# A change to a kernel

A Trainium2 kernel in Tile. Each change is traced through the code before it is run; then its result is given, and at the end why.

## The inputs

From the reference program:

~~~python
kernel_name = 'mk_gnn_preln_d1_gnn_r8_bad59f'
def setup_inputs(seed: int=0):
    np.random.seed(seed)
    _w = jnp.asarray
    def _rec_inputs():
        import jax
        import jax.numpy as jnp
        _gk = jax.random.key(seed)
        x = -0.0003713 + 1 * jax.random.normal(jax.random.fold_in(_gk, 1), (12500, 256), jnp.float32)
        src = jax.random.randint(jax.random.fold_in(_gk, 2), (200000,), 0, 12500, jnp.int32)
        dst = jnp.minimum((12500 * jax.random.uniform(jax.random.fold_in(_gk, 3), (200000,)) ** 2.0).astype(jnp.int32), 99999)
        _o = jnp.argsort(dst, stable=True)
        src = src[_o]
        dst = dst[_o]
        return (x, src, dst)
    x, src, dst = _rec_inputs()
    def _L0_gnn_setup():
        import jax, jax.numpy as jnp
        import numpy as np
        N, HID, HEADS = (6250, 256, 8)
        D = HID // HEADS
        E = 100000
        def _gnn_layer(x, edge_index, Wq, bq, Wk, bk, Wv, bv, Wskip, bskip, gamma, beta):
            n = x.shape[0]
            src, dst = (edge_index[0], edge_index[1])
            q = (x @ Wq + bq).reshape(n, HEADS, D)
            k = (x @ Wk + bk).reshape(n, HEADS, D)
            v = (x @ Wv + bv).reshape(n, HEADS, D)
            logits = jnp.einsum('ehd,ehd->eh', q[dst], k[src]) / jnp.sqrt(jnp.float32(D))
            seg_max = jax.ops.segment_max(logits, dst, num_segments=n)
            expv = jnp.exp(logits - seg_max[dst])
            denom = jax.ops.segment_sum(expv, dst, num_segments=n)
            attn = expv / denom[dst]
            agg = jax.ops.segment_sum(attn[:, :, None] * v[src], dst, num_segments=n)
            out = agg.reshape(n, HID) + (x @ Wskip + bskip)
            h = jax.nn.gelu(out, approximate=False)
            y = x + h
            mu = jnp.mean(y, axis=-1, keepdims=True)
            var = jnp.var(y, axis=-1, keepdims=True)
            return (y - mu) / jnp.sqrt(var + 1e-05) * gamma + beta
        key = jax.random.key(seed)
        ks = jax.random.split(key, 12)
        s = 0.02
        x = jax.random.normal(ks[0], (N, HID), dtype=jnp.float32)
        edge_index = jax.random.randint(ks[1], (2, E), 0, N, dtype=jnp.int64)
        Wq = jax.random.normal(ks[2], (HID, HID), dtype=jnp.float32) * s
        bq = jnp.zeros((HID,), dtype=jnp.float32)
        Wk = jax.random.normal(ks[3], (HID, HID), dtype=jnp.float32) * s
        bk = jnp.zeros((HID,), dtype=jnp.float32)
        Wv = jax.random.normal(ks[4], (HID, HID), dtype=jnp.float32) * s
        bv = jnp.zeros((HID,), dtype=jnp.float32)
        Wskip = jax.random.normal(ks[5], (HID, HID), dtype=jnp.float32) * s
        bskip = jnp.zeros((HID,), dtype=jnp.float32)
        gamma = jnp.ones((HID,), dtype=jnp.float32)
        beta = jnp.zeros((HID,), dtype=jnp.float32)
        return {'x': x, 'edge_index': edge_index, 'Wq': Wq, 'bq': bq, 'Wk': Wk, 'bk': bk, 'Wv': Wv, 'bv': bv, 'Wskip': Wskip, 'bskip': bskip, 'gamma': gamma, 'beta': beta}
    _L0_gnn_all = _L0_gnn_setup()
    _L0_gnn_in = {k: v for k, v in _L0_gnn_all.items() if k in ('Wq', 'bq', 'Wk', 'bk', 'Wv', 'bv', 'Wskip', 'bskip', 'gamma', 'beta')}
    del _L0_gnn_all
    return {'x': x, 'src': src, 'dst': dst, 'L0_gnn_Wq': _L0_gnn_in['Wq'], 'L0_gnn_bq': _L0_gnn_in['bq'], 'L0_gnn_Wk': _L0_gnn_in['Wk'], 'L0_gnn_bk': _L0_gnn_in['bk'], 'L0_gnn_Wv': _L0_gnn_in['Wv'], 'L0_gnn_bv': _L0_gnn_in['bv'], 'L0_gnn_Wskip': _L0_gnn_in['Wskip'], 'L0_gnn_bskip': _L0_gnn_in['bskip'], 'L0_gnn_gamma': _L0_gnn_in['gamma'], 'L0_gnn_beta': _L0_gnn_in['beta']}
~~~

## The kernel

This version passes the check below. Parts that the changes do not touch are left out, as marked.

~~~python
import math
from contextlib import ExitStack
import concourse.bass as bass
import concourse.tile as tile
from concourse import mybir
from concourse._compat import with_exitstack
from concourse.bass import ds
from concourse.masks import make_identity
F32 = mybir.dt.float32
BF16 = mybir.dt.bfloat16
I32 = mybir.dt.int32
AF = mybir.ActivationFunctionType
# ... lines 13 to 15 left out
PSUM = bass.MemoryType.PSUM
DRAM = bass.MemoryType.DRAM
P = 128
HEADS = 8
BIG = 1.0e38
OFF = 1 << 20
EPS = 1e-5
S = 8
K = 3
CH = K * P
WN = 64
NARROW = {0: 0, 2: 32, 1: 64, 3: 96}
WNN = 32
# ... lines 29 to 34 left out
def gnn_kernel(ctx: ExitStack, tc: tile.TileContext, x, src, dst, Wq, bq, Wk, bk, Wv, bv,
               Wskip, bskip, gamma, beta, out):
    nc = tc.nc
    N, HID = x.shape
    E = src.shape[0]
    D = HID // HEADS
    KC = HID // P
    SUMS = HEADS * (D + 1)
    KV = 2 * HID
    NBLK = N // P + 1
    NP = NBLK * P
    NB = next(n for n in (7, 6, 5, 4, 3, 2, 1) if NBLK % n == 0)
    assert HID % P == 0 and NP + P <= OFF and NBLK <= P and N > P
    dram = ctx.enter_context(tc.tile_pool(name="dram", bufs=1, space=DRAM))
# ... lines 49 to 51 left out
    st_tab = dram.tile([NP, 2], F32, name="st_tab")
# ... lines 53 to 64 left out
    def weights(t, w):
        nc.sync.dma_start(t, w.rearrange("(c p) n -> p c n", p=P))
# ... lines 67 to 69 left out
    def pieces(b3, b, scale):
        with tc.tile_pool(name="pcs", bufs=1) as pool:
# ... lines 72 to 93 left out
        ps = psum.tile([P, KC, P], F32, name="ps_t")
# ... lines 95 to 109 left out
    def project():
        last, products = None, []
        def behind(ins, other):
            tc.add_manual_dep(ins.ins, other.ins.name, mybir.DependencyInfo(
# ... lines 114 to 118 left out
        with tc.tile_pool(name="proj_c", bufs=1) as cpool, \
                tc.tile_pool(name="proj", bufs=2) as pool, \
                tc.tile_pool(name="proj_ps", bufs=2, space=PSUM) as psum:
# ... lines 122 to 143 left out
            for g, (b0, n) in enumerate(zip(starts, sizes)):
# ... lines 145 to 161 left out
                for b in range(n):
                    ins = nc.vector.bn_stats(st[:, b, :], xt[:, b, :])
# ... lines 164 to 171 left out
                last = nc.vector.scalar_tensor_tensor(nr[:, :, 0], mv[:, :, 0], -1.0, nr[:, :, 1],
# ... lines 173 to 178 left out
                for b in range(n):
                    hT = transposed(pool, psum, h[:, b, :])
                    ps_kv = psum.tile([P, 2 * HID], F32, name="ps_kv", bufs=4)
                    for c in range(KC):
                        ins = nc.tensor.matmul(ps_kv, hT[:, c, :], w_kv[:, c, :], start=c == 0,
# ... lines 184 to 190 left out
    def queries(q_tab):
        with tc.tile_pool(name="qry", bufs=2) as pool, \
                tc.tile_pool(name="qry_ps", bufs=2, space=PSUM) as psum:
# ... lines 194 to 205 left out
    def finish(pool, psum, n, xt, sums, weights, mr, b_s, o):
# ... lines 207 to 218 left out
            ps = psum.tile([P, HID], F32, name="ps_s")
# ... lines 220 to 225 left out
        rstd = pool.tile([P, n], F32, name="rstd2")
# ... lines 227 to 236 left out
    NST = -(-(LEN + LEN // 128) // (CH - 1))
    SLACK = NST * (CH - 1) - LEN
    NT = NP + P
    NSLOT = (NBLK + S - 1) // 2 * 2
    assert NSLOT <= P
    pl = ctx.enter_context(tc.tile_pool(name="plan", bufs=1))
# ... lines 243 to 245 left out
    slot_row = pl.tile([1, NSLOT // 2, 4], I32, name="slot_row")
# ... lines 247 to 250 left out
    with tc.tile_pool(name="pln", bufs=1) as pool, tc.tile_pool(name="pln_e", bufs=1) as ep, \
            tc.tile_pool(name="pln_ps", bufs=1, space=PSUM) as psum:
# ... lines 253 to 261 left out
    with branch.Else():
# ... lines 263 to 266 left out
        with tc.tile_pool(name="gfin", bufs=2) as pool, \
                tc.tile_pool(name="gfin_c", bufs=1) as cpool, \
                tc.tile_pool(name="gfin_ps", bufs=2, space=PSUM) as psum:
            b_s = cpool.tile([P, HID], F32, name="b_s")
            rows(b_s, bskip)
            for b0 in range(0, NBLK, NB):
                xt = pool.tile([P, NB, HID], F32, name="x_f")
                sums = pool.tile([P, NB, SUMS], F32, name="sums")
                mr = pool.tile([P, NB, 2], F32, name="mr_f")
# ... lines 276 to 298 left out
def load_edges(nc, pool, a, E, C, fill, name):
    t = pool.tile([P, C], I32, name=name)
    full, rest = divmod(E, C)
# ... lines 302 to 313 left out
def make_plan(tc, pool, ep, psum, src, dst, N, LEN, NST, SLACK, NT, dram, ident, flag, idx, d0_row,
              slot_row, e_tab, pen_tab, products):
    nc = tc.nc
    E = src.shape[0]
    STEP = CH - 1
    C = -(-max(E, (S - 1) * LEN + SLACK + STEP * NST + 1) // P)
# ... lines 320 to 346 left out
    last = pool.tile([NST, S], F32, name="last")
# ... lines 348 to 351 left out
    more = pool.tile([NST, S - 1], F32, name="more")
# ... lines 353 to 361 left out
    at = pool.tile([NST, S], F32, name="at_f")
# ... lines 363 to 370 left out
    for t, tab in ((dch, dst_p), (sch, src_p)):
# ... lines 372 to 377 left out
    for s in range(S):
        ps = psum.tile([P, K, NST], F32, name="ps_i")
        for j in range(K):
            ins = nc.tensor.transpose(ps[:, j, :], sf[:, s, j * P:(j + 1) * P],
# ... lines 382 to 394 left out
    turn = pool.tile([NST, S], F32, name="turn")
# ... lines 396 to 402 left out
    line = pool.tile([1, 2, S], F32, name="line")
# ... lines 404 to 410 left out
    for i, w in enumerate((WNN, WN)):
# ... lines 412 to 417 left out
    nc.vector.tensor_scalar(bad[:, 2, :S - 1], more[0:1, :], float(SLACK), None, op0=OP.is_ge)
    F = NST * S
# ... lines 420 to 434 left out
    nc.vector.tensor_scalar(full, done, float(P), None, op0=OP.is_ge)
# ... lines 436 to 443 left out
    one = pool.tile([1, F], F32, name="one", tag="ge_t")
    nc.vector.memset(one, 1.0)
    gvu = ep.tile([1, 3, F], F32, name="gvu", tag="hd")
    nc.vector.tensor_tensor_scan(gvu[:, 0], one, more_b, 0.0, op0=OP.mult, op1=OP.add)
# ... lines 448 to 483 left out
    nc.vector.tensor_scalar(k[:, 5:6], k[:, 3:4], 0.0, float(N - P), op0=OP.max, op1=OP.min)
    nc.vector.scalar_tensor_tensor(k[:, 6:7], k[:, 6:7], float(NT), k[:, 5:6], op0=OP.mult,
                                   op1=OP.add)
    ps = psum.tile([1, 3, P], F32, name="ps_w")
    for i in range(3):
        nc.tensor.transpose(ps[:, i, :], k[:, 5 + i:6 + i], ident)
    M = slot_row.shape[1] * 2
    for i in range(2):
        nc.vector.tensor_copy(slot_row[:, :, 2 * i:2 * i + 2],
                              ps[:, i, :M].rearrange("o (m b) -> o m b", b=2))
    due = pool.tile([1, M], I32, name="due")
    nc.gpsimd.iota(due, pattern=[[1, M // 2], [0, 2]], base=0, channel_multiplier=0)
    nc.vector.tensor_scalar(due, due, FIN_RATE, None, op0=OP.mult)
    nc.vector.tensor_scalar(due, due, 5, None, op0=OP.arith_shift_right)
    late = pool.tile([1, 2, M], F32, name="late")
    nc.vector.tensor_copy(late[:, 0], due)
# ... lines 500 to 502 left out
    slot = pool.tile([NST, CH], F32, name="slot_n")
    nc.gpsimd.iota(slot, pattern=[[1, CH]], base=0, channel_multiplier=0,
                   allow_small_or_imprecise_dtypes=True)
# ... lines 506 to 514 left out
    for i, w in enumerate((WNN, WN)):
# ... lines 516 to 530 left out
    def row(r, make):
        t = pool.tile([NST, S, CH], BF16, name="row5", bufs=2)
        make(t)
        nc.sync.dma_start(e_tab[:, r * S:(r + 1) * S, :], t)
    row(5, lambda t: nc.vector.tensor_tensor(t, dl, turn[:, :, None].to_broadcast([NST, S, CH]),
                                             op=OP.is_equal))
    nc.vector.memset(df[:, :, CH:], 0.0)
    row(2, lambda t: nc.vector.tensor_copy(t, dl))
# ... lines 539 to 547 left out
    row(1, lambda t: nc.vector.tensor_copy(t, dl))
    row(0, lambda t: nc.vector.tensor_tensor(t, real[:, :, :CH], dl, op=OP.subtract))
    ps = psum.tile([2, P], F32, name="ps_w")
# ... lines 551 to 553 left out
    ps1 = psum.tile([1, 2], F32, name="ps_w")
# ... lines 555 to 563 left out
def make_near(tc, near, near_n):
    nc = tc.nc
    wide = S * WN
    with tc.tile_pool(name="near", bufs=1) as pool:
# ... lines 568 to 580 left out
        for out, cols in ((near, wide), (near_n, near_n.shape[1])):
# ... lines 582 to 584 left out
            if cols == wide:
                iota(n, [[0, S], [1, WN]])
                iota(grp, [[1, S], [0, WN]])
                for s, at in NARROW.items():
                    lo = s * WN + at % WN
                    rest = s * WN + (at + WNN) % WN
                    iota(n[:, lo:lo + WNN], [[1, WNN]])
                    nc.vector.memset(n[:, rest:rest + WNN], NOWHERE)
# ... lines 593 to 615 left out
            if cols < wide:
                ends = pool.tile([6 * S, 1], F32, name="near_e")
                nc.vector.tensor_sub(ends, pick[:, 3:4], pick[:, 5:6])
                for a, w in ((0, WNN), (P, WN)):
                    last = slice(a + w - 1, a + 4 * w, w)
                    nc.vector.tensor_scalar(out[:, last], grp[:, last], ends, None, op0=OP.mult)
def walk_streams(tc, N, HID, NST, ident, idx, d0_row, slot_row, near, near_n, e_tab, pen_tab, h_tab,
                 kv_tab, st_tab, table, x, out, w_q, w_s, one_row, b_q3, b_s3, gam, bet, eps):
    nc = tc.nc
    KV = kv_tab.shape[1]
    SUMS = HID + HEADS
    D = HID // HEADS
    SH = S * HEADS
    KC = HID // P
    NT = table.shape[1]
    NPAIR = slot_row.shape[1]
    tab = table.rearrange("s n d -> (s n) d")
    latest = {}
    def keep(ins):
        before = latest.get(ins.ins.engine)
        if before is not None:
            tc.add_manual_dep(ins.ins, before, mybir.DependencyInfo(
                mybir.DependencyClass.NoSync, mybir.DependencyReason.DATA), reason="kept order")
        latest[ins.ins.engine] = ins.ins.name
        return ins
    def loaded(a, most):
        return nc.values_load_multi_w_load_instructions(
            a, engines=[SP], min_val=0, max_val=most,
            skip_runtime_bounds_check_because=IN_RANGE)[1]
# ... lines 645 to 654 stand in the diff
                self.keep(nc.sync.dma_start(self.sums[:, b, :], tab[ds(row, P), :]))
# ... lines 656 to 662 stand in the diff
        def divisors(self):
            self.den = self.pool.tile([P, 2, HEADS], F32, name="den")
            self.keep(nc.vector.tensor_scalar(self.den, self.sums[:, :, :HEADS], 1e-30, None,
                                              op0=OP.max))
            self.keep(nc.vector.reciprocal(self.den, self.den))
        def turn(self):
            ps = self.ps_h()
            for b in range(2):
                for c in range(KC):
                    self.keep(nc.tensor.transpose(ps[:, b, c, :], self.h[:, b, c * P:(c + 1) * P],
                                                  ident))
# ... lines 674 to 680 stand in the diff
                self.den[:, :, :, None].to_broadcast([P, 2, HEADS, D])))
        def shift(self, engine):
            self.keep(engine.tensor_add(self.x, self.x,
                                        bet[:, None, :].to_broadcast([P, 2, HID])))
        def skip(self):
            self.ps = self.ps_o()
            self.keep(nc.tensor.matmul(self.ps, one_row, b_s3, start=True, stop=False,
                                       skip_group_check=True))
            for b in range(2):
                for c in range(KC):
                    self.keep(nc.tensor.matmul(self.ps[:, b, :], self.hT[:, b, c, :], w_s[:, c, :],
                                               start=False, stop=False, skip_group_check=True))
        def add(self):
            for b in range(2):
# ... lines 695 to 702 stand in the diff
            st = self.pool.tile([P, 2, 6], F32, name="st")
            self.mv = self.pool.tile([P, 2, 2], F32, name="mv")
            for b in range(2):
                self.keep(nc.vector.bn_stats(st[:, b, :], self.g[:, b, :]))
            for b in range(2):
                self.keep(nc.vector.bn_aggr(self.mv[:, b, :], st[:, b, :]))
            for b in range(2):
                self.keep(nc.vector.scalar_tensor_tensor(
                    self.g[:, b, :], self.g[:, b, :], self.mv[:, b, 0:1], gam, op0=OP.subtract,
                    op1=OP.mult))
        def root(self):
            self.rstd = self.pool.tile([P, 2], F32, name="rstd")
            self.keep(nc.scalar.activation(self.rstd, self.mv[:, :, 1], AF.Sqrt, bias=eps))
        def scale(self):
# ... lines 717 to 727 stand in the diff
            return es.enter_context(tc.tile_pool(name=name, bufs=bufs, **kw))
        one = pool_of("wk1", 1)
        gath = pool_of("gath", 5)
        early = pool_of("early", 3)
        hold = pool_of("hold", 2)
        hot = pool_of("hot", 2)
        work = pool_of("work", 2)
        fin = pool_of("fin", 2)
        qe_ps = pool_of("qe_ps", 2, space=PSUM)
        hot_ps = pool_of("hot_ps", 2, space=PSUM)
        xt_ps = pool_of("xt_ps", 1, space=PSUM)
        ag_ps = pool_of("ag_ps", 1, space=PSUM)
        ones = one.tile([P, 1], F32, name="ones")
        nc.vector.memset(ones, 1.0)
        low0 = one.tile([SH, 1], F32, name="low0")
        nc.vector.memset(low0, -BIG)
        wden = []
        for i in range(2):
            t = one.tile([P, S, HEADS], F32, name=f"wden{i}")
            nc.vector.memset(t, 1.0)
            wden.append(t)
        def nodes(c):
            return loaded(d0_row[0:1, c * S:(c + 1) * S], N - 1)
        dummy = one.tile([1, 2], F32, name="dummy")
        nc.vector.memset(dummy, 1.0)
        def table_of(function):
            keep(nc.scalar.activation(dummy[:, 1:2], dummy[:, 0:1], function))
# ... lines 755 to 757 left out
        def prefetch(c):
            g = step[c]
            g["et"] = early.tile([6 * S, CH], BF16, name="et")
            keep(nc.sync.dma_start(g["et"], e_tab[c]))
            g["pen"] = early.tile([P, CH + 1], F32, name="pen")
            keep(nc.sync.dma_start(g["pen"], bass.AP(
                tensor=pen_tab.tensor, offset=pen_tab.offset + c * 2 * S * (CH + 1),
                ap=[[CH + 1, 2 * S], [0, HEADS], [1, CH + 1]])))
        def windows(c):
            hw = step[c]["hw"] = hold.tile([P, 3, HID], F32, name="hw")
            for s, node in enumerate(nodes(c)):
                i, at, w = where(s)
                keep(nc.sync.dma_start(hw[at:at + w, i, :], h_tab[ds(node, w), :]))
        def turn_windows(c, part):
            g = step[c]
            tiles = (range(1), range(1, 3))[part]
            ps = hot_ps.tile([P, 2, KC, P], F32, name="ps_hot")[:, :len(tiles)]
            for b, i in enumerate(tiles):
                for k in range(KC):
                    keep(nc.tensor.transpose(ps[:, b, k, :], g["hw"][:, i, k * P:(k + 1) * P],
                                             ident))
            g["hwT"] = hold.tile([P, 2, KC, P], F32, name="hwT", bufs=1)[:, :len(tiles)]
            keep(nc.scalar.copy(g["hwT"], ps))
        def queries(c, part):
# ... lines 782 to 786 left out
            ps = hot_ps.tile([P, 2, HID], F32, name="ps_hot")[:, :n]
            keep(nc.tensor.matmul(ps, one_row, b_q3[:, :n], start=True, stop=False,
                                  skip_group_check=True))
            for b in range(n):
                for k in range(KC):
                    keep(nc.tensor.matmul(ps[:, b, :], g["hwT"][:, b, k, :], w_q[:, k, :],
                                          start=False, stop=k == KC - 1, skip_group_check=True))
            keep(nc.scalar.copy(g["qw"][:, tiles, :], ps))
        def gather(c, j):
            t = gath.tile([P, S, KV], F32, name="kv")
            for s in range(S):
                nc.gpsimd.indirect_dma_start(
                    out=t[:, s, :], out_offset=None, in_=kv_tab[:, :],
                    in_offset=bass.IndirectOffsetOnAxis(ap=idx[:, s, j, c:c + 1], axis=0))
            step[c].setdefault("kv", []).append(t)
        def hot_e(c, i):
            if i == 0:
                step[c]["to_e"] = hot.tile([P, S // 2, CH], F32, name="to_e")
            ps = hot_ps.tile([P, S * WN], F32, name="ps_hot")
            keep(nc.tensor.matmul(ps[:, :CH], near[:, i * P:(i + 1) * P], step[c]["et"],
                                  start=True, stop=True))
            keep(nc.scalar.activation(step[c]["to_e"][:, i, :], ps[:, :CH], AF.Relu, scale=-1.0,
                                      bias=ones))
        def hot_n(c, j):
            n = near_n.shape[1]
            if j == 0:
                step[c]["to_n"] = hot.tile([P, K, n], F32, name="to_n", bufs=1)
            ps = hot_ps.tile([P, S * WN], F32, name="ps_hot")[:, :n]
            keep(nc.tensor.matmul(ps, step[c]["et"][:, j * P:(j + 1) * P], near_n, start=True,
                                  stop=True))
            keep(nc.scalar.activation(step[c]["to_n"][:, j, :], ps, AF.Relu, scale=-1.0,
                                      bias=ones))
        def spread(c, j, half):
            g = step[c]
            ps = qe_ps.tile([P, 2, 2, HID], F32, name="ps_qe")
            for a in range(2):
                for b in range(2):
                    r = slice(b * WN, (b + 1) * WN)
                    keep(nc.tensor.matmul(ps[:, b, a, :],
                                          g["to_e"][r, 2 * half + a, j * P:(j + 1) * P],
                                          g["qw"][r, (half + a) * half, :], start=True, stop=True))
            g["qe", half] = ps
        def times(c, j, half):
            g = step[c]
            if half == 0:
                g["prod"] = work.tile([P, S, HID], F32, name="prod", bufs=1)
            four = slice(4 * half, 4 * half + 4)
            keep(nc.vector.tensor_tensor(
                g["prod"][:, four, :].rearrange("p (a b) d -> p a b d", a=2),
                g["qe", half].rearrange("p b a d -> p a b d"),
                g["kv"][j][:, four, :HID].rearrange("p (a b) d -> p a b d", a=2), op=OP.mult))
        def total(c, j):
            g = step[c]
            if j == 0:
                g["L"] = work.tile([P, K, SH], F32, name="L")
            keep(nc.vector.tensor_reduce(g["L"][:, j, :].rearrange("p (s h) -> p s h", s=S),
                                         g["prod"].rearrange("p s (h d) -> p s h d", h=HEADS),
                                         AX.X, OP.add))
        def turn(c, j):
            g = step[c]
            if j == 0:
                g["xt"] = xt_ps.tile([P, 512], F32, name="ps_x")
            keep(nc.tensor.transpose(g["xt"][:SH, j * P:(j + 1) * P], g["L"][:, j, :], ident))
            if j == 0:
                keep(nc.scalar.copy(g["xt"][:SH, 0:1],
                                    low0 if c == 0 else step[c - 1]["M"][:, CH - 1:]))
        def maxima(c):
            g = step[c]
            X, R, pen = g["xt"][:SH, :CH], g["xt"][SH:, :CH], g["pen"]
            M = g["M"] = work.tile([SH, CH], F32, name="M")
            W = g["W"] = work.tile([SH, CH], F32, name="W")
            keep(nc.vector.tensor_tensor_scan(R, pen[:SH, :CH], X, -BIG, op0=OP.add, op1=OP.max))
            keep(nc.vector.tensor_tensor_scan(mirrored(M, 0, CH), mirrored(pen[SH:, :], 1, CH),
                                              mirrored(R, 0, CH), -BIG, op0=OP.add, op1=OP.max))
            keep(nc.vector.tensor_tensor(W, X, M, op=OP.subtract))
            keep(nc.scalar.activation(W, W, AF.Exp))
        def turn_back(c):
            g = step[c]
            g["w"] = g["xt"][:, :K * SH].rearrange("p (k n) -> p k n", k=K)
            for j in range(K):
                keep(nc.tensor.transpose(g["w"][:, j, :], g["W"][:, j * P:(j + 1) * P],
                                         ident[:SH, :SH]))
        def weights(c):
            g = step[c]
            g["vw"] = [work.tile([P, S, SUMS], F32, name="vw", bufs=K) for _ in range(K)]
            keep(nc.scalar.copy(wden[c % 2][0:1], g["kv"][0][0:1, :, HID - HEADS:HID]))
            for j in range(1, K):
                keep(nc.scalar.copy(g["vw"][j][:, :, :HEADS],
                                    g["w"][:, j, :].rearrange("p (s h) -> p s h", s=S)))
        def weigh(c, j):
            g = step[c]
            t = g["vw"][j]
            wj = g["w"][:, j, :].rearrange("p (s h) -> p s h", s=S)
            keep(nc.vector.tensor_tensor(
                t[:, :, HEADS:].rearrange("p s (h d) -> p s h d", h=HEADS),
                wj[:, :, :, None].to_broadcast([P, S, HEADS, D]),
                g["kv"][j][:, :, HID:].rearrange("p s (h d) -> p s h d", h=HEADS), op=OP.mult))
            if j == 0:
                keep(nc.vector.tensor_tensor(t[:, :, :HEADS], wj, wden[c % 2], op=OP.mult))
        def add_up(c, i, tiles=range(K)):
            g = step[c]
            streams = [s for s in range(S) if where(s)[0] == i]
            if tiles[0] == 0:
                g["ps", i] = (hot_ps.tile([P, 2 * HID], F32, name="ps_hot") if i == 1 else
                              ag_ps.tile([P, 2 * HID], F32, name="ps_a"))[:, :SUMS]
            ps = g["ps", i]
            for j in tiles:
                for s in streams:
                    _, at, w = where(s)
                    keep(nc.tensor.matmul(ps[at:at + w, :],
                                          g["to_n"][:, j, i * P + at:i * P + at + w],
                                          g["vw"][j][:, s, :], start=j == 0, stop=j == K - 1,
                                          skip_group_check=True))
            if tiles[-1] < K - 1:
                return
            if i == 0:
                g["sums"] = work.tile([P, 3, SUMS], F32, name="sums_w", bufs=1)
                g["nodes"] = nodes(c)
            keep(nc.scalar.copy(g["sums"][:, i, :], ps))
            if c + 1 < NST and i != 1:
                carry(c, i)
            for s in streams:
                _, at, w = where(s)
                keep(nc.sync.dma_start(table[s, ds(g["nodes"][s], w - 1), :],
                                       g["sums"][at:at + w - 1, i, :]))
        def carry(c, i):
            sums, kv = step[c]["sums"], step[c + 1]["kv"][0][0:1, :, HID - HEADS:]
            if i == 0:
                for s, at in NARROW.items():
                    r = at + WNN - 1
                    keep(nc.sync.dma_start(kv[:, s:s + 1, :], sums[r:r + 1, 0:1, :]))
            else:
                for b in range(2):
                    r = b * WN + WN - 1
                    keep(nc.sync.dma_start(kv[:, 4 + b::2, :], sums[r:r + 1, 1:3, :]))
        due = {}
        for m in range(NPAIR):
            due.setdefault(min(NST, FIN_FIRST + m * FIN_RATE // 32), []).append(m)
        assert all(len(ms) == 1 for c, ms in due.items() if c < NST)
        rest = due.get(NST - 1, []) + due.get(NST, [])
        prefetch(0)
        windows(0)
        prefetch(1)
        for j in range(K):
            gather(0, j)
        windows(1)
        prefetch(2)
        nc.vector.memset(step[0]["kv"][0][0:1, :, HID - HEADS:], 0.0)
        for i in range(S // 2):
            hot_e(0, i)
        for c in range(2):
# ... lines 938 to 940 left out
            if c == 0:
                windows(2)
                for half in range(2):
                    spread(0, 0, half)
        for i in range(S // 2):
            hot_e(1, i)
        for j in range(K - 1):
            for half in range(2):
                times(0, j, half)
                spread(0, j + 1, half)
# ... lines 951 to 960 stand in the diff
                                     "p (b d) -> p b d", b=2),
                                 keep)
# ... lines 963 to 977 stand in the diff
            turn(c, K - 1)
            if before:
                before.scale()
                before.store()
            if pair:
                pair.turn()
                pair.divisors()
                pair.skip()
            if c + 2 < NST:
                turn_windows(c + 2, 0)
            maxima(c)
            if pair:
                table_of(AF.Gelu)
                pair.divide()
                pair.shift(nc.vector)
# ... lines 993 to 1000 stand in the diff
                queries(c + 2, 0)
            if pair:
                pair.gelu()
            if c + 2 < NST:
                turn_windows(c + 2, 1)
                hot_e(c + 2, 0)
                queries(c + 2, 1)
                for i in range(1, S // 2):
                    hot_e(c + 2, i)
            weigh(c, 1)
            add_up(c, 0, range(K - 1))
# ... lines 1012 to 1077 stand in the diff
    KV = kv_tab.shape[1]
    D = HID // HEADS
    SUMS = HID + HEADS
    ROW = SUMS + HEADS
    T = 8
    C = -(-E // (P * T)) * T
# ... lines 1084 to 1089 left out
    edge = walk.enter_context(tc.tile_pool(name="edge", bufs=1))
    dst_i = load_edges(nc, edge, dst, E, C, N, "dst_g")
    src_i = load_edges(nc, edge, src, E, C, 0, "src_g")
    with tc.tile_pool(name="zero", bufs=1) as pool:
# ... lines 1094 to 1100 left out
        nc.vector.memset(first0[:, :SUMS], 0.0)
        nc.vector.memset(first0[:, SUMS:], -BIG)
# ... lines 1103 to 1106 left out
    same = edge.tile([P, C], F32, name="same")
    slot = edge.tile([P, C], I32, name="slot")
    label = edge.tile([P, 2], F32, name="label")
    with tc.tile_pool(name="prep", bufs=1) as pool:
# ... lines 1111 to 1126 left out
    for i in range(2):
        pen = edge.tile([P, SC + 1], F32, name=f"pen{i}")
        nc.vector.memset(pen, -BIG)
        PEN.append(pen)
    gath = walk.enter_context(tc.tile_pool(name="gath", bufs=3))
    acc = walk.enter_context(tc.tile_pool(name="acc", bufs=4))
    small = walk.enter_context(tc.tile_pool(name="small", bufs=3))
    loaded = {}
    def gather(c):
        qt = gath.tile([P, T, HID], F32, name="qt")
        kvt = gath.tile([P, T, KV], F32, name="kvt")
        for j in range(T):
            t = c * T + j
            for o, tab, idx in ((qt, q_tab, dst_i), (kvt, kv_tab, src_i)):
                nc.gpsimd.indirect_dma_start(
                    out=o[:, j, :], out_offset=None, in_=tab[:, :],
                    in_offset=bass.IndirectOffsetOnAxis(ap=idx[:, t:t + 1], axis=0))
        loaded[c] = (qt, kvt)
    for c in range(min(2, NCHUNK)):
        gather(c)
    prev_m = prev_a = None
    scatters = []
    for c in range(NCHUNK):
        if c + 2 < NCHUNK:
            gather(c + 2)
        qt, kvt = loaded.pop(c)
        X = small.tile([P, HEADS, T + 1], F32, name="X")
# ... lines 1154 to 1161 left out
        nc.scalar.activation(
            pen[:, :SC].rearrange("p (h t) -> p h t", h=HEADS)[:, :, 1:],
            same[:, None, c * T:(c + 1) * T].to_broadcast([P, HEADS, T]), AF.Copy,
            scale=BIG, bias=-BIG)
        R = small.tile([P, HEADS, T + 1], F32, name="R")
        M = small.tile([P, HEADS, T + 1], F32, name="M")
# ... lines 1168 to 1172 left out
        W = small.tile([P, HEADS, T + 1], F32, name="W")
        nc.vector.tensor_sub(W, X, M)
        nc.scalar.activation(W, W, AF.Exp)
        A = acc.tile([P, T + 1, ROW], F32, name="A")
        if c:
            nc.vector.tensor_mul(heads(A[:, 0, :SUMS]), heads(prev_a[:, T, :SUMS]),
                                 W[:, :, 0:1].to_broadcast([P, HEADS, D + 1]))
        else:
            nc.vector.memset(A[:, 0, :SUMS], 0.0)
        a4 = A[:, 1:, :SUMS].rearrange("p t (h d) -> p t h d", h=HEADS)
# ... lines 1183 to 1187 left out
        nc.scalar.copy(A[:, 1:, SUMS:], M[:, :, 1:].rearrange("p h t -> p t h"))
        for j in range(T):
            t = c * T + j
            nc.vector.scalar_tensor_tensor(A[:, j + 1, :SUMS], A[:, j, :SUMS], same[:, t:t + 1],
                                           A[:, j + 1, :SUMS], op0=OP.mult, op1=OP.add)
            if t < C - 1:
# ... lines 1194 to 1197 left out
                tc.declare_no_dep(s.ins, group="rows", reason="a row of the table is written once")
                tc.add_to_no_dep_group("rows", s.ins)
                scatters.append(s)
        prev_m, prev_a = M, A
    with tc.tile_pool(name="mrg", bufs=1) as pool, \
            tc.tile_pool(name="mrg_ps", bufs=1, space=PSUM) as psum:
        firsts = pool.tile([P, ROW], F32, name="firsts")
        ld = nc.sync.dma_start(firsts, table[NP:, :])
        for s in scatters[-6 * T:]:
            tc.add_manual_dep(ld.ins, s.ins.name,
# ... lines 1208 to 1212 left out
        ps = psum.tile([P, 2, P], F32, name="ps_lab")
# ... lines 1214 to 1223 left out
        for j in range(2):
            mT = psum.tile([P, HEADS, P], F32, name="ps_m")
            for h in range(HEADS):
                nc.tensor.transpose(mT[:, h, :],
                                    part[j][:, SUMS + h:SUMS + h + 1].to_broadcast([P, P]), ident)
# ... lines 1229 to 1233 left out
        scaled = pool.tile([P, 2, SUMS], F32, name="scaled")
        for i in range(2):
            nc.vector.tensor_max(fac[:, i], best[:, i, 0], best[:, i, 1])
            nc.vector.tensor_sub(fac[:, i], part[i][:, SUMS:], fac[:, i])
        nc.scalar.activation(fac, fac, AF.Exp)
        for i in range(2):
            nc.vector.tensor_mul(heads(scaled[:, i]), heads(part[i][:, :SUMS]),
# ... lines 1241 to 1248 left out
        before = pool.tile([P, 2, P], F32, name="before")
# ... lines 1250 to 1257 left out
        for i in range(2):
            ps = psum.tile([P, SUMS], F32, name=f"ps_sum{i}")
            for j in range(2):
                nc.tensor.matmul(ps, eq[:, j, i, :], scaled[:, j], start=j == 0, stop=j == 1)
            row = pool.tile([P, ROW], F32, name=f"row{i}")
            nc.vector.tensor_copy(row[:, :SUMS], ps)
            nc.vector.memset(row[:, SUMS:], 0.0)
            nc.gpsimd.indirect_dma_start(
                out=table[:, :],
                out_offset=bass.IndirectOffsetOnAxis(ap=where_i[:, i:i + 1], axis=0),
                in_=row, in_offset=None, bounds_check=LASTROW, oob_is_err=False)
    walk.close()
def sort_edges(tc, src_i, dst_i, sorted_d, ident, nblk):
    nc = tc.nc
    C = dst_i.shape[1]
    with tc.tile_pool(name="srt", bufs=1) as one, tc.tile_pool(name="srt2", bufs=2) as two, \
            tc.tile_pool(name="srt_ps", bufs=1, space=PSUM) as psum:
        lane = one.tile([P, P], F32, name="lane")
        nc.gpsimd.iota(lane, pattern=[[1, P]], base=0, channel_multiplier=0,
                       allow_small_or_imprecise_dtypes=True)
        step = one.tile([P, P], F32, name="s_step")
        nc.gpsimd.iota(step, pattern=[[1, P]], base=0, channel_multiplier=-1,
                       allow_small_or_imprecise_dtypes=True)
        above = one.tile([P, P], F32, name="above")
        below = one.tile([P, P], F32, name="below")
        nc.vector.tensor_scalar(above, step, 0.0, None, op0=OP.is_gt)
        nc.vector.tensor_scalar(below, step, 0.0, None, op0=OP.is_lt)
        ones = one.tile([P, P], F32, name="ones")
        nc.vector.memset(ones, 1.0)
        part = one.tile([P, C], I32, name="part")
        d = one.tile([P, C], F32, name="s_d")
        lo = one.tile([P, C], F32, name="lo")
        hi = one.tile([P, C], F32, name="hi")
# ... lines 1291 to 1295 left out
        base = one.tile([P, nblk], F32, name="base")
        nc.vector.memset(base, 0.0)
        def one_hot(i):
            col = two.tile([P, 2], F32, name="col")
            nc.vector.tensor_copy(col[:, 0:1], lo[:, ds(i, 1)])
            nc.vector.tensor_copy(col[:, 1:2], hi[:, ds(i, 1)])
# ... lines 1302 to 1305 left out
            ps = psum.tile([P, nblk], F32, name="ps_cnt")
# ... lines 1307 to 1311 left out
        ps_a = psum.tile([P, nblk], F32, name="ps_a")
        ps_b = psum.tile([P, nblk], F32, name="ps_b")
        nc.tensor.matmul(ps_a, above, base, start=True, stop=True)
# ... lines 1315 to 1321 left out
        with tc.For_i(0, C, 1) as i:
# ... lines 1323 to 1325 left out
            ps_t = psum.tile([P, 2, P], F32, name="ps_hl")
# ... lines 1327 to 1339 left out
            at = two.tile([P, 1], I32, name="at")
            nc.vector.tensor_add(at, pos[:, 0:1], pos[:, 1:2])
            nc.vector.tensor_add(base, base, ps)
            pair = two.tile([P, 2], I32, name="pair")
# ... lines 1344 to 1354 left out
def kernel(**inputs):
# ... lines 1356 to 1362 left out
    for name in _INS:
        a = _np.ascontiguousarray(inputs[name])
        arrays[f"in_{name}_dram"] = a
        args.append(nc.dram_tensor(f"in_{name}_dram", a.shape, _mybir.dt.from_np(a.dtype),
                                   kind="ExternalInput").ap())
    args.append(nc.dram_tensor("out_0_dram", inputs['x'].shape, _mybir.dt.float32,
# ... lines 1369 to 1373 left out
~~~

## The check

Each version is built for the chip and then run in the instruction-level simulator with its race detector on. The run must end, and the outputs must be finite and agree with the reference within bounds. A version can fail by a data race, a semaphore race, a deadlock, NaN or inf, wrong values, a read of memory that it has not written, or a refusal by the build. The simulator fills memory that was never written with NaN and refuses most reads of bytes that still belong to an earlier tile. Tile gives a tile its slot at its first write; tiles of one tag take their slots in the order in which the code first writes them, while other ready work may be reordered; a deadlock over slots is found when the kernel is built.

## Change 1, to the kernel above

~~~diff
--- before.py
+++ after.py
@@ -645,10 +645,17 @@
     class Pair:
         def __init__(self, pool, m, ps_h, ps_o, keep):
             self.pool, self.m, self.ps_h, self.ps_o, self.keep = pool, m, ps_h, ps_o, keep
-        def fetch(self):
+        def places(self):
             self.sums = self.pool.tile([P, 2, SUMS], F32, name="sums")
             self.x = self.pool.tile([P, 2, HID], F32, name="x_f")
             self.mr = self.pool.tile([P, 2, 2], F32, name="mr_f")
+            self.h = self.pool.tile([P, 2, HID], F32, name="h", bufs=1)
+            self.o = self.pool.tile([P, 2, HID], F32, name="o")
+            self.g = self.sums.rearrange("p b d -> p (b d)")[:, :2 * HID].rearrange(
+                "p (b d) -> p b d", b=2)
+            self.y = self.o
+        def fetch(self):
+            self.places()
             nodes = loaded(slot_row[0:1, self.m, 0:2], N - P)
             rows = loaded(slot_row[0:1, self.m, 2:4], S * NT - P)
             for b, (node, row) in enumerate(zip(nodes, rows)):
@@ -656,7 +663,6 @@
                 self.keep(nc.sync.dma_start(self.x[:, b, :], x[ds(node, P), :]))
                 self.keep(nc.sync.dma_start(self.mr[:, b, :], st_tab[ds(node, P), :]))
         def norm(self):
-            self.h = self.pool.tile([P, 2, HID], F32, name="h", bufs=1)
             for b in range(2):
                 self.keep(nc.scalar.activation(self.h[:, b, :], self.x[:, b, :], AF.Relu,
                                                scale=self.mr[:, b, 1:2], bias=self.mr[:, b, 0:1]))
@@ -674,7 +680,6 @@
             self.hT = self.pool.tile([P, 2, KC, P], F32, name="hT", bufs=1)
             self.keep(nc.scalar.copy(self.hT, ps))
         def divide(self):
-            self.o = self.pool.tile([P, 2, HID], F32, name="o")
             self.keep(nc.vector.tensor_mul(
                 self.o.rearrange("p b (h d) -> p b h d", h=HEADS),
                 self.sums[:, :, HEADS:].rearrange("p b (h d) -> p b h d", h=HEADS),
@@ -695,8 +700,6 @@
                 self.keep(nc.tensor.matmul(self.ps[:, b, :], ident, self.o[:, b, :], start=False,
                                            stop=True, skip_group_check=True))
         def gelu(self):
-            self.g = self.sums.rearrange("p b d -> p (b d)")[:, :2 * HID].rearrange(
-                "p (b d) -> p b d", b=2)
             self.keep(nc.scalar.activation(self.g, self.ps, AF.Gelu))
         def stats(self):
             self.keep(nc.vector.tensor_add(self.g, self.g, self.h))
@@ -717,11 +720,31 @@
             self.keep(nc.vector.reciprocal(self.rstd, self.rstd))
             for b in range(2):
                 self.keep(nc.vector.scalar_tensor_tensor(
-                    self.o[:, b, :], self.g[:, b, :], self.rstd[:, b:b + 1], self.x[:, b, :],
+                    self.y[:, b, :], self.g[:, b, :], self.rstd[:, b:b + 1], self.x[:, b, :],
                     op0=OP.mult, op1=OP.add))
         def store(self):
             for b, node in enumerate(loaded(slot_row[0:1, self.m, 0:2], N - P)):
-                self.keep(nc.sync.dma_start(out[ds(node, P), :], self.o[:, b, :]))
+                self.keep(nc.sync.dma_start(out[ds(node, P), :], self.y[:, b, :]))
+    class Last(Pair):
+        def __init__(self, pool, m, room, small, ps_h, ps_o, keep):
+            Pair.__init__(self, pool, m, ps_h, ps_o, keep)
+            self.room, self.mr = room, small
+        def places(self):
+            room = self.room
+            self.sums = room[:, :2 * SUMS].rearrange("p (b d) -> p b d", b=2)
+            self.x = room[:, 2 * SUMS:2 * SUMS + 2 * HID].rearrange("p (b d) -> p b d", b=2)
+            self.h = room[:, 2 * SUMS + 2 * HID:2 * SUMS + 4 * HID].rearrange(
+                "p (b d) -> p b d", b=2)
+            self.o = self.g = self.sums[:, :, HEADS:]
+            self.y = self.x
+        def fetch_rows(self):
+            self.places()
+            for b, node in enumerate(loaded(slot_row[0:1, self.m, 0:2], N - P)):
+                self.keep(nc.sync.dma_start(self.x[:, b, :], x[ds(node, P), :]))
+                self.keep(nc.sync.dma_start(self.mr[:, b, :], st_tab[ds(node, P), :]))
+        def fetch_sums(self):
+            for b, row in enumerate(loaded(slot_row[0:1, self.m, 2:4], S * NT - P)):
+                self.keep(nc.sync.dma_start(self.sums[:, b, :], tab[ds(row, P), :]))
     rest = []
     with ExitStack() as es:
         def pool_of(name, bufs, **kw):
@@ -951,10 +974,9 @@
             total(0, j)
             turn(0, j)
         pair = before = None
-        for c in range(NST):
-            more = c + 1 < NST
+        for c in range(NST - 1):
             pair_next = None
-            if c in due and c < NST - 1:
+            if c in due:
                 pair_next = Pair(fin, due[c][0],
                                  lambda: hot_ps.tile([P, 2, KC, P], F32, name="ps_hot"),
                                  lambda: ag_ps.tile([P, 2 * HID], F32, name="ps_a").rearrange(
@@ -963,15 +985,13 @@
                 pair_next.fetch()
             if c + 3 < NST:
                 windows(c + 3)
-            if more:
-                gather(c + 1, 0)
-                gather(c + 1, 1)
+            gather(c + 1, 0)
+            gather(c + 1, 1)
             if pair:
                 pair.norm()
             for half in range(2):
                 times(c, K - 1, half)
-                if more:
-                    spread(c + 1, 0, half)
+                spread(c + 1, 0, half)
                 hot_n(c, half)
             total(c, K - 1)
             hot_n(c, 2)
@@ -993,8 +1013,7 @@
             turn_back(c)
             weights(c)
             weigh(c, 0)
-            if more:
-                gather(c + 1, 2)
+            gather(c + 1, 2)
             if pair:
                 pair.add()
             if c + 2 < NST:
@@ -1012,66 +1031,126 @@
             weigh(c, 2)
             if pair:
                 table_of(AF.Sqrt)
-            if more:
-                times(c + 1, 0, 0)
-                spread(c + 1, 1, 0)
-                times(c + 1, 0, 1)
-                spread(c + 1, 1, 1)
-                total(c + 1, 0)
-                add_up(c, 0, range(K - 1, K))
-                if c + 3 < NST:
-                    prefetch(c + 3)
-                turn(c + 1, 0)
-                add_up(c, 1)
-                if pair:
-                    pair.stats()
-                    pair.root()
-                    table_of(AF.Exp)
-                times(c + 1, 1, 0)
-                spread(c + 1, 2, 0)
-                times(c + 1, 1, 1)
-                spread(c + 1, 2, 1)
-                total(c + 1, 1)
-                add_up(c, 2)
-                turn(c + 1, 1)
-            else:
-                add_up(c, 0, range(K - 1, K))
-                for i in (1, 2):
-                    add_up(c, i)
-                if pair:
-                    pair.stats()
-                    pair.root()
+            times(c + 1, 0, 0)
+            spread(c + 1, 1, 0)
+            times(c + 1, 0, 1)
+            spread(c + 1, 1, 1)
+            total(c + 1, 0)
+            add_up(c, 0, range(K - 1, K))
+            if c + 3 < NST:
+                prefetch(c + 3)
+            turn(c + 1, 0)
+            add_up(c, 1)
+            if pair:
+                pair.stats()
+                pair.root()
+                table_of(AF.Exp)
+            times(c + 1, 1, 0)
+            spread(c + 1, 2, 0)
+            times(c + 1, 1, 1)
+            spread(c + 1, 2, 1)
+            total(c + 1, 1)
+            add_up(c, 2)
+            turn(c + 1, 1)
             before, pair = pair, pair_next
             if c > 1:
                 step[c - 2] = None
+        c = NST - 1
+        assert len(rest) <= 6
+        mrs = one.tile([P, 6, 2, 2], F32, name="mr_l")
+        lasts, banks = [], {}
+        def room(i):
+            if i % 2 == 0:
+                room.tile = gath.tile([P, S, KV], F32, name="kv").rearrange("p s d -> p (s d)")
+            half = S * KV // 2
+            return room.tile[:, i % 2 * half:i % 2 * half + half]
+        def bank(i):
+            def get():
+                if i % 2 == 0:
+                    banks[i // 2] = qe_ps.tile([P, 2, 2, HID], F32, name="ps_qe")
+                return banks[i // 2][:, i % 2]
+            return get
+        def last(i):
+            if i < len(rest):
+                lasts.append(Last(fin, rest[i], room(i), mrs[:, i],
+                                  lambda: hot_ps.tile([P, 2, KC, P], F32, name="ps_hot"),
+                                  bank(i), keep))
+                lasts[i].fetch_rows()
+        for i in range(4):
+            last(i)
+        if pair:
+            pair.norm()
+        for half in range(2):
+            times(c, K - 1, half)
+            hot_n(c, half)
+        total(c, K - 1)
+        hot_n(c, 2)
+        turn(c, K - 1)
         if before:
             before.scale()
             before.store()
-    with tc.tile_pool(name="fin2", bufs=3) as pool, \
-            tc.tile_pool(name="fin2_ps", bufs=2, space=PSUM) as psum:
-        pairs = [Pair(pool, m, lambda: psum.tile([P, 2, KC, P], F32, name="ps_t"),
-                      lambda: psum.tile([P, 2, HID], F32, name="ps_s"), lambda ins: ins)
-                 for m in rest]
-        for i in range(len(pairs) + 2):
-            if i < len(pairs):
-                pair = pairs[i]
-                pair.fetch()
-                pair.norm()
-                pair.divisors()
-                pair.divide()
-                pair.shift(nc.gpsimd)
-                pair.turn()
-            if 0 < i <= len(pairs):
-                pair = pairs[i - 1]
-                pair.skip()
-                pair.add()
-                pair.gelu()
-            if i > 1:
-                pair = pairs[i - 2]
-                pair.stats()
-                pair.root()
-                pair.scale()
-                pair.store()
+        for p in lasts[:2]:
+            p.norm()
+        if pair:
+            pair.turn()
+            pair.divisors()
+            pair.skip()
+        maxima(c)
+        if pair:
+            table_of(AF.Gelu)
+            pair.divide()
+            pair.shift(nc.vector)
+        turn_back(c)
+        weights(c)
+        weigh(c, 0)
+        for i in range(4, 6):
+            last(i)
+        if pair:
+            pair.add()
+            pair.gelu()
+        for p in lasts[:2]:
+            p.turn()
+            p.skip()
+        for p in lasts[2:4]:
+            p.norm()
+        weigh(c, 1)
+        for i in range(3):
+            add_up(c, i, range(K - 1))
+        weigh(c, 2)
+        for i in range(3):
+            add_up(c, i, range(K - 1, K))
+        for p in lasts:
+            p.fetch_sums()
+        if pair:
+            pair.stats()
+            pair.root()
+            pair.scale()
+            table_of(AF.Gelu)
+        for p in lasts[2:4]:
+            p.turn()
+            p.skip()
+        for p in lasts[4:]:
+            p.norm()
+        for p in lasts:
+            p.shift(nc.vector)
+        if pair:
+            pair.store()
+        for i, p in enumerate(lasts):
+            if i > 3:
+                p.turn()
+                p.skip()
+            p.divisors()
+            p.divide()
+            p.add()
+            p.gelu()
+        table_of(AF.Sqrt)
+        for i in range(len(lasts) + 1):
+            if i < len(lasts):
+                lasts[i].stats()
+                lasts[i].root()
+            if i:
+                lasts[i - 1].scale()
+                lasts[i - 1].store()
 def walk_partitions(tc, src, dst, N, NP, HID, ident, flag, q_tab, kv_tab, table, dram):
     nc = tc.nc
     E = src.shape[0]
~~~

### Trace

1. The diff, hunk by hunk.
- `places()` gathers the allocations of `sums`, `x_f`, `mr_f`, `h`, `o` and the view `g`, and adds `self.y = self.o`. `norm`, `divide` and `gelu` lose theirs.
- `scale` and `store` use `self.y`.
- New class `Last`: `sums`, `x` and `h` are slices of a `kv` room, `o` and `g` alias `sums[:, :, HEADS:]`, `y` is `x`. Its fetch is split into rows and sums.
- The loop runs `range(NST - 1)`, and the `more` tests go.
- A hand-written tail for `c = NST - 1` replaces the last trip and the `fin2` pools. It touches tags `kv` (5 slots), `ps_qe` (2), `ps_hot` (2), `ps_a` (1), `ps_x` (1) and the new tile `mr_l`. Its `add_up` calls come in a new order.

2. Allocation moved into `places()`. Does an early `tile()` call take the single `h` slot too soon? A slot is given at first write, and `h` is first written in `norm`, one trip after the fetch. The previous pair's last use of `h` is `stats`, at the end of its own trip, while the next pair's `norm` is in the following trip. The order of first writes is unchanged.

3. Room extents. HID=256, KV=512, SUMS=264. `half = S * KV // 2` = 2048 floats. `sums` takes 0..527, `x` 528..1039, `h` 1040..1551. All fit and are disjoint. `h` is written by `norm`, `x` and `mr` by `fetch_rows`, and `sums` by `fetch_sums`, each before its first read. `norm` reads the unshifted `x`, and the norms of lasts 0..5 all precede `p.shift(nc.vector)`.

4. Aliases in `Last`. `divide` writes `sums[:, :, 8:]` from the same elements times `den`. Source and output coincide element for element, and `den` is its own tile. `add` sends `o` through the PE into PSUM, then `gelu` overwrites those bytes from PSUM, a tracked write after read. `scale` writes `y = x` over its own `x` operand at the same positions. Values hold.

5. `kv` slots. The five tiles before room 0 are (c-1,1), (c-1,2), (c,0), (c,1), (c,2). Room 0 needs (c-1,1) free and room 1 needs (c-1,2), both read last by `weigh(c-1, ...)` in the loop's last trip. Room 2 needs (c,0), whose last reader is `weigh(c, 0)`, and `last(4)` stands after it. No cycle arises on the SP queue here.

6. `ps_qe` tiles. [P,2,2,256] F32 is 4096 B, two banks, so `banks[i // 2][:, i % 2]` is one whole bank of 512 floats. A `start=True` for one pair clears only its own bank. Lasts 0,1 take one tile and 2,3 the other. Last 4 asks for a third only inside the final loop, after lasts 0 and 1 have run `gelu`. The `times(c, K-1, half)` reads that free the old tiles come first. This closes.

7. PSUM total: 4 banks for `qe_ps`, 2 for `hot_ps`, 1 for `xt_ps`, 1 for `ag_ps`, which is 8. So `ag_ps` has exactly one slot: `ag_ps = pool_of("ag_ps", 1, space=PSUM)`.

8. Users of `ps_a` in the tail. A leftover `pair` takes it in `pair.skip()` and its last reader is `pair.gelu()`, ahead of every `add_up`. That tile is free in time.

9. The split accumulation: `for i in range(3): add_up(c, i, range(K - 1))`, then `weigh(c, 2)`, then `for i in range(3): add_up(c, i, range(K - 1, K))`. Can three groups be open at once? In `add_up`, with `tiles[0] == 0`, `g["ps", i]` is a `hot_ps` tile if `i == 1`, else `ag_ps.tile(..., name="ps_a")`.
- i=0, tiles 0,1: `ps_a` is first written, and its slot is taken. `tiles[-1]` = 1 < 2, so the function returns before the copy out.
- i=1, tiles 0,1: one `ps_hot` slot, also left open.
- i=2, tiles 0,1: a second `ps_a` tile wants the only slot.
The i=0 tile has accessors still to come: the matmuls with j=2, and `keep(nc.scalar.copy(g["sums"][:, 0, :], ps))`. Both belong to the second loop.

10. Is i=2 really non-empty? `where` is left out. The `sums_w` tile has 3 groups, and `carry` takes `sums[r:r + 1, 1:3, :]` for streams `4 + b::2`, so streams 6 and 7 live in group 2. Its matmuls exist.

11. Could reordering free the slot? Every matmul goes through `keep`, which adds an edge to the previous instruction of that engine. The PE order is therefore fixed: group 0 j=0,1; group 1 j=0,1; group 2 j=0,1; then group 0 j=2. Group 2's first matmul waits for the release of group 0's tile. That release waits for the copy. The copy waits for group 0's j=2 matmuls, which are kept behind group 2's. The cycle is closed on every schedule.

12. Did the loop have the same shape? There only group 0 was split, with `add_up(c, 0, range(K - 1, K))` finishing and copying out before `add_up(c, 1)` and `add_up(c, 2)`. At most one `ps_a` tile was open. The removed `else` branch also finished group 0 before group 2. The new order is what opens two.

13. Remaining places. `assert len(rest) <= 6` depends on `FIN_FIRST` and `FIN_RATE`, which are left out, so nothing is concluded from it. `fetch_sums` stands after the table stores in program order, with a DRAM tile as source. `hT` with one slot is turned and consumed per pair. `st`, `mv` and `rstd` have at most two live, since `scale` of i-1 follows `root` of i. Operand placement is legal: the PE writes PSUM, and ScalarE and VectorE read it.

14. Weighing. The slot arithmetic of the rooms and of the query banks holds, and no value fault was found. The one-slot `ps_a` requested by group 2 while group 0 is unfinished is certain, and slot allocation meets it while the kernel is being built, before any simulation. The forecast is a deadlock over the `ag_ps` slot.

Verdict before the run: it deadlocks (chance of passing: 3 in 100).

### Result

The version deadlocked.

~~~text
DeadlockException: Deadlock detected!
Tile ps_a_23820 (needed by I-23821, InstMatmult from kernel.py::919) is waiting for a slot of tag 'ps_a' (without tag= or offset=, a tile's tag is its name) of pool 'ag_ps' (bufs=1); all of that tag's slots are held by ps_a_23806.
If the tiles on a line above must be live at the same time, raise bufs= for their tag or give some of them another tag.
  line 1449, in kernel: with _tile.TileContext(nc) as tc:
~~~

## Trying a fix

Steps 9 to 11 found it: ps_a_23820, wanted by matmul I-23821, is group 2's tile, and ps_a_23806, group 0's, holds the only slot of ag_ps (bufs=1). Group 2 needs another home in the tail; ps_hot has two slots, of which the open groups use only one.

~~~diff
--- before.py
+++ after.py
@@ -911,5 +911,6 @@
             streams = [s for s in range(S) if where(s)[0] == i]
             if tiles[0] == 0:
-                g["ps", i] = (hot_ps.tile([P, 2 * HID], F32, name="ps_hot") if i == 1 else
+                g["ps", i] = (hot_ps.tile([P, 2 * HID], F32, name="ps_hot")
+                               if i == 1 or (i == 2 and c == NST - 1) else
                               ag_ps.tile([P, 2 * HID], F32, name="ps_a"))[:, :SUMS]
             ps = g["ps", i]
~~~

In the tail, group 0 alone takes ps_a, and groups 1 and 2 take the two ps_hot slots. The turns of lasts 0 and 1 are copied out before, and no other ps_hot tile is asked for until all three groups are copied to sums_w. The PSUM total stays at 8 banks and loop trips are unchanged. The remaining risk is a second fault in the long tail, such as the aliases of Last or the reused kv rooms; their order was recounted without a cycle. Chance of passing: 86 in 100.

The patched version passed the check.

The run confirms that the patched order builds and that the tail's values agree with the reference; the patched version was not run on a chip. The patch cures the fault and keeps the tail's order. It gives up only slack in `ps_hot`: groups 1 and 2 now hold both slots until their copies, so the transposes of lasts 2 and 3 wait for them. The printed lines show no second place to mend.

## Why change 1 failed

The deciding rule is slot allocation: a tile whose tag has no free slot waits for the release of an earlier one, and that release waits for all of its accessors. If one of those accessors is ordered behind the waiting write and no other slot of the tag can come free, the build stops. The wait for a held slot and the stop at the build come from the check's text and the message, and that a release depends on all accessors comes from the Tile page; the order comes from the code. The loop before the tail was protected because it splits only group 0 and finishes it before group 2 starts, as did the removed `else` branch.

On a chip. The build stops while the instructions are being ordered, so no program exists and nothing reaches a chip.

The trace in hindsight. Step 9 decided it by walking the three partial groups against the single slot counted in step 7, and step 11 closed the cycle through `keep`. Step 10 rested on `where`, which is left out, but argued soundly from `sums[r:r + 1, 1:3, :]` and `kv[:, 4 + b::2, :]`; the message confirms a second `ps_a` request. The doubt in step 13 about `assert len(rest) <= 6` is settled by the patched version, which keeps the assert and builds. That pass also bears out, in the simulator, the room extents of step 3, the aliases of step 4 and the `ps_qe` sharing of step 6, as far as the length of `rest` exercises them.

To carry over. When an accumulation is split so that several groups stay open at once, count the open PSUM tiles per tag against `bufs`, and see whether a fixed engine order puts the finishing matmuls or the copy out behind the one that waits for the slot. The same holds for any tag, in SBUF too: no accessor that a tile's release needs may be ordered behind the write that waits for its slot, unless another slot of the tag can come free.
